# Query and key bias in the attention layer moved from the PSUM evacuation into the projection's matmul accumulation

A Trainium2 kernel in raw Bass, reviewed for correctness before it was run.

## The reference

~~~python
import numpy as np
import jax
import jax.numpy as jnp
def _softmax(x, axis=-1):
    return jax.nn.softmax(x, axis=axis)
def _gelu(x):
    return jax.nn.gelu(x, approximate=True)
def _silu(x):
    return jax.nn.silu(x)
def _sigmoid(x):
    return jax.nn.sigmoid(x)
def _layernorm(x, axis=-1, eps=1e-5):
    m = jnp.mean(x, axis=axis, keepdims=True)
    v = jnp.var(x, axis=axis, keepdims=True)
    return (x - m) / jnp.sqrt(v + eps)
def _scatter_add(tgt, idx, src, axis=0):
    return tgt.at[idx].add(src)
def _segment_sum(src, seg, n):
    return jax.ops.segment_sum(src, seg, n)
kernel_name = 'mk_conv_seq_d2_conv_nchw128_4f1c5e'
def setup_inputs(seed: int = 0):
    np.random.seed(seed)
    _w = jnp.asarray
    def _rec_inputs():
        import jax
        import jax.numpy as jnp
        _gk = jax.random.key(seed)
        x = -0.0005207 + 1.001 * jax.random.normal(jax.random.fold_in(_gk, 1), (4, 128, 64, 64), jnp.float32)
        return x
    x = _rec_inputs()
    def _L0_conv_setup():
        import jax, jax.numpy as jnp
        import numpy as np
        NUM_GROUPS = 32
        EPS = 1e-05
        def group_norm(x, w, b):
            B, C, H, W = x.shape
            xg = x.reshape(B, NUM_GROUPS, -1)
            mean = jnp.mean(xg, axis=-1, keepdims=True)
            var = jnp.var(xg, axis=-1, keepdims=True)
            h = ((xg - mean) * jax.lax.rsqrt(var + EPS)).reshape(B, C, H, W)
            return h * w[None, :, None, None] + b[None, :, None, None]
        key = jax.random.key(seed)
        ks = jax.random.split(key, 3)
        B, C, H, W = (4, 128, 64, 64)
        x = jax.random.normal(ks[0], (B, C, H, W), dtype=jnp.float32)
        norm_w = jnp.ones((C,), jnp.float32)
        norm_b = jnp.zeros((C,), jnp.float32)
        qkv_w = jax.random.normal(ks[1], (3 * C, C), dtype=jnp.float32) * C ** (-0.5)
        qkv_b = jnp.zeros((3 * C,), jnp.float32)
        proj_w = jax.random.normal(ks[2], (C, C), dtype=jnp.float32) * C ** (-0.5)
        proj_b = jnp.zeros((C,), jnp.float32)
        return {'x': x, 'norm_w': norm_w, 'norm_b': norm_b, 'qkv_w': qkv_w, 'qkv_b': qkv_b, 'proj_w': proj_w, 'proj_b': proj_b}
    _L0_conv_all = _L0_conv_setup()
    _L0_conv_in = {k: v for k, v in _L0_conv_all.items() if k in ('norm_w', 'norm_b', 'qkv_w', 'qkv_b', 'proj_w', 'proj_b', )}
    del _L0_conv_all
    def _L1_conv_setup():
        import jax, jax.numpy as jnp
        import numpy as np
        def conv2d(x, w, stride=1, padding=1):
            return jax.lax.conv_general_dilated(x, w, (stride, stride), [(padding, padding)] * 2, dimension_numbers=('NCHW', 'OIHW', 'NCHW'))
        def batchnorm(x, g, b, eps=1e-05):
            m = x.mean(axis=(0, 2, 3), keepdims=True)
            v = x.var(axis=(0, 2, 3), keepdims=True)
            return g[None, :, None, None] * (x - m) * jax.lax.rsqrt(v + eps) + b[None, :, None, None]
        def deform_conv(x, offset, w):
            B, C, H, W = x.shape
            N = 9
            xp = jnp.pad(x, ((0, 0), (0, 0), (1, 1), (1, 1)))
            Hp, Wp = (H + 2, W + 2)
            dn = jnp.arange(-1, 2, dtype=x.dtype)
            pn_x = jnp.repeat(dn, 3)
            pn_y = jnp.tile(dn, 3)
            off = offset.transpose(0, 2, 3, 1)
            px = jnp.arange(1, H + 1, dtype=x.dtype)[None, :, None, None] + pn_x + off[..., :N]
            py = jnp.arange(1, W + 1, dtype=x.dtype)[None, None, :, None] + pn_y + off[..., N:]
            px = jnp.clip(px, 0, Hp - 1)
            py = jnp.clip(py, 0, Wp - 1)
            fx = jnp.floor(jax.lax.stop_gradient(px))
            fy = jnp.floor(jax.lax.stop_gradient(py))
            x0 = jnp.clip(fx, 0, Hp - 1)
            x1 = jnp.clip(fx + 1, 0, Hp - 1)
            y0 = jnp.clip(fy, 0, Wp - 1)
            y1 = jnp.clip(fy + 1, 0, Wp - 1)
            xf = xp.reshape(B, C, Hp * Wp)
            def gather(ix, iy):
                idx = (ix * Wp + iy).astype(jnp.int32).reshape(B, 1, -1)
                return jnp.take_along_axis(xf, idx, axis=2).reshape(B, C, H, W, N)
            g_lt = ((1 + (x0 - px)) * (1 + (y0 - py)))[:, None]
            g_rb = ((1 - (x1 - px)) * (1 - (y1 - py)))[:, None]
            g_lb = ((1 + (x0 - px)) * (1 - (y1 - py)))[:, None]
            g_rt = ((1 - (x1 - px)) * (1 + (y0 - py)))[:, None]
            xo = g_lt * gather(x0, y0) + g_rb * gather(x1, y1) + g_lb * gather(x0, y1) + g_rt * gather(x1, y0)
            xo = xo.reshape(B, C, H, W, 3, 3).transpose(0, 1, 2, 4, 3, 5).reshape(B, C, H * 3, W * 3)
            return jax.lax.conv_general_dilated(xo, w, (3, 3), 'VALID', dimension_numbers=('NCHW', 'OIHW', 'NCHW'))
        key = jax.random.key(seed)
        ks = jax.random.split(key, 4)
        B, Cin, P, H, W = (16, 128, 128, 56, 56)
        return {'x': jax.random.normal(ks[0], (B, Cin, H, W), jnp.float32), 'w1': jax.random.normal(ks[1], (P, Cin, 3, 3), jnp.float32) * 0.05, 'g1': jnp.ones((P,), jnp.float32), 'b1': jnp.zeros((P,), jnp.float32), 'w_off': jax.random.normal(ks[2], (18, P, 3, 3), jnp.float32) * 0.01, 'b_off': jnp.zeros((18,), jnp.float32), 'w2': jax.random.normal(ks[3], (P, P, 3, 3), jnp.float32) * 0.05, 'g2': jnp.ones((P,), jnp.float32), 'b2': jnp.zeros((P,), jnp.float32)}
    _L1_conv_all = _L1_conv_setup()
    _L1_conv_in = {k: v for k, v in _L1_conv_all.items() if k in ('w1', 'g1', 'b1', 'w_off', 'b_off', 'w2', 'g2', 'b2', )}
    del _L1_conv_all
    return {
        "x": x,
        "L0_conv_norm_w": _L0_conv_in["norm_w"],
        "L0_conv_norm_b": _L0_conv_in["norm_b"],
        "L0_conv_qkv_w": _L0_conv_in["qkv_w"],
        "L0_conv_qkv_b": _L0_conv_in["qkv_b"],
        "L0_conv_proj_w": _L0_conv_in["proj_w"],
        "L0_conv_proj_b": _L0_conv_in["proj_b"],
        "L1_conv_w1": _L1_conv_in["w1"],
        "L1_conv_g1": _L1_conv_in["g1"],
        "L1_conv_b1": _L1_conv_in["b1"],
        "L1_conv_w_off": _L1_conv_in["w_off"],
        "L1_conv_b_off": _L1_conv_in["b_off"],
        "L1_conv_w2": _L1_conv_in["w2"],
        "L1_conv_g2": _L1_conv_in["g2"],
        "L1_conv_b2": _L1_conv_in["b2"],
    }
def reference(x, L0_conv_norm_w, L0_conv_norm_b, L0_conv_qkv_w, L0_conv_qkv_b, L0_conv_proj_w, L0_conv_proj_b, L1_conv_w1, L1_conv_g1, L1_conv_b1, L1_conv_w_off, L1_conv_b_off, L1_conv_w2, L1_conv_g2, L1_conv_b2):
    import jax
    import jax.numpy as jnp
    def _L0_conv_ref(x, norm_w, norm_b, qkv_w, qkv_b, proj_w, proj_b):
        import jax, jax.numpy as jnp
        import numpy as np
        NUM_GROUPS = 32
        EPS = 1e-05
        def group_norm(x, w, b):
            B, C, H, W = x.shape
            xg = x.reshape(B, NUM_GROUPS, -1)
            mean = jnp.mean(xg, axis=-1, keepdims=True)
            var = jnp.var(xg, axis=-1, keepdims=True)
            h = ((xg - mean) * jax.lax.rsqrt(var + EPS)).reshape(B, C, H, W)
            return h * w[None, :, None, None] + b[None, :, None, None]
        B, C, H, W = x.shape
        N = H * W
        scale = C ** (-0.5)
        h = group_norm(x, norm_w, norm_b)
        qkv = jnp.einsum('bchw,dc->bdhw', h, qkv_w) + qkv_b[None, :, None, None]
        q, k, v = jnp.split(qkv.reshape(B, 3 * C, N), 3, axis=1)
        attn = jax.nn.softmax(jnp.einsum('bcn,bcm->bnm', q, k) * scale, axis=-1)
        out = jnp.einsum('bnm,bcm->bcn', attn, v).reshape(B, C, H, W)
        out = jnp.einsum('bchw,dc->bdhw', out, proj_w) + proj_b[None, :, None, None]
        return x + out
    def _L1_conv_ref(x, w1, g1, b1, w_off, b_off, w2, g2, b2):
        import jax, jax.numpy as jnp
        import numpy as np
        def conv2d(x, w, stride=1, padding=1):
            return jax.lax.conv_general_dilated(x, w, (stride, stride), [(padding, padding)] * 2, dimension_numbers=('NCHW', 'OIHW', 'NCHW'))
        def batchnorm(x, g, b, eps=1e-05):
            m = x.mean(axis=(0, 2, 3), keepdims=True)
            v = x.var(axis=(0, 2, 3), keepdims=True)
            return g[None, :, None, None] * (x - m) * jax.lax.rsqrt(v + eps) + b[None, :, None, None]
        def deform_conv(x, offset, w):
            B, C, H, W = x.shape
            N = 9
            xp = jnp.pad(x, ((0, 0), (0, 0), (1, 1), (1, 1)))
            Hp, Wp = (H + 2, W + 2)
            dn = jnp.arange(-1, 2, dtype=x.dtype)
            pn_x = jnp.repeat(dn, 3)
            pn_y = jnp.tile(dn, 3)
            off = offset.transpose(0, 2, 3, 1)
            px = jnp.arange(1, H + 1, dtype=x.dtype)[None, :, None, None] + pn_x + off[..., :N]
            py = jnp.arange(1, W + 1, dtype=x.dtype)[None, None, :, None] + pn_y + off[..., N:]
            px = jnp.clip(px, 0, Hp - 1)
            py = jnp.clip(py, 0, Wp - 1)
            fx = jnp.floor(jax.lax.stop_gradient(px))
            fy = jnp.floor(jax.lax.stop_gradient(py))
            x0 = jnp.clip(fx, 0, Hp - 1)
            x1 = jnp.clip(fx + 1, 0, Hp - 1)
            y0 = jnp.clip(fy, 0, Wp - 1)
            y1 = jnp.clip(fy + 1, 0, Wp - 1)
            xf = xp.reshape(B, C, Hp * Wp)
            def gather(ix, iy):
                idx = (ix * Wp + iy).astype(jnp.int32).reshape(B, 1, -1)
                return jnp.take_along_axis(xf, idx, axis=2).reshape(B, C, H, W, N)
            g_lt = ((1 + (x0 - px)) * (1 + (y0 - py)))[:, None]
            g_rb = ((1 - (x1 - px)) * (1 - (y1 - py)))[:, None]
            g_lb = ((1 + (x0 - px)) * (1 - (y1 - py)))[:, None]
            g_rt = ((1 - (x1 - px)) * (1 + (y0 - py)))[:, None]
            xo = g_lt * gather(x0, y0) + g_rb * gather(x1, y1) + g_lb * gather(x0, y1) + g_rt * gather(x1, y0)
            xo = xo.reshape(B, C, H, W, 3, 3).transpose(0, 1, 2, 4, 3, 5).reshape(B, C, H * 3, W * 3)
            return jax.lax.conv_general_dilated(xo, w, (3, 3), 'VALID', dimension_numbers=('NCHW', 'OIHW', 'NCHW'))
        out = jax.nn.relu(batchnorm(conv2d(x, w1), g1, b1))
        offsets = conv2d(out, w_off) + b_off[None, :, None, None]
        out = batchnorm(deform_conv(out, offsets, w2), g2, b2)
        return jax.nn.relu(out + x)
    def _gn(v, G=32, eps=1e-5):
        B_, C_, H_, W_ = v.shape
        g = v.reshape(B_, G, C_ // G, H_, W_)
        m = jnp.mean(g, axis=(2, 3, 4), keepdims=True)
        s = jnp.var(g, axis=(2, 3, 4), keepdims=True)
        return ((g - m) / jnp.sqrt(s + eps)).reshape(v.shape)
    def _ln_c(v, eps=1e-6):
        m = jnp.mean(v, axis=1, keepdims=True)
        s = jnp.var(v, axis=1, keepdims=True)
        return (v - m) / jnp.sqrt(s + eps)
    def _ln_t(v, eps=1e-5):
        m = jnp.mean(v, axis=-1, keepdims=True)
        s = jnp.var(v, axis=-1, keepdims=True)
        return (v - m) / jnp.sqrt(s + eps)
    def _to_tokens(v):
        B_, C_, H_, W_ = v.shape
        return v.reshape(B_, C_, H_ * W_).transpose(0, 2, 1)
    def _from_tokens(t, like):
        B_, C_, H_, W_ = like.shape
        return t.transpose(0, 2, 1).reshape(B_, C_, H_, W_)
    x = _L0_conv_ref(x, L0_conv_norm_w, L0_conv_norm_b, L0_conv_qkv_w, L0_conv_qkv_b, L0_conv_proj_w, L0_conv_proj_b)
    x = _L1_conv_ref(x, L1_conv_w1, L1_conv_g1, L1_conv_b1, L1_conv_w_off, L1_conv_b_off, L1_conv_w2, L1_conv_g2, L1_conv_b2)
    return x
_drawn_inputs = setup_inputs
def setup_inputs(seed=0):
    import zlib
    import numpy as np
    out = dict(_drawn_inputs(seed))
    spreads = {'L0_conv_norm_w': (1.0, 0.2),
     'L0_conv_norm_b': (0.0, 0.1),
     'L0_conv_qkv_b': (0.0, 0.1),
     'L0_conv_proj_b': (0.0, 0.1),
     'L1_conv_g1': (1.0, 0.2),
     'L1_conv_b1': (0.0, 0.1),
     'L1_conv_b_off': (0.0, 0.1),
     'L1_conv_g2': (1.0, 0.2),
     'L1_conv_b2': (0.0, 0.1)}
    factors = {}
    for name, (base, spread) in spreads.items():
        noise = np.random.default_rng([zlib.crc32(name.encode()), seed]).standard_normal(out[name].shape)
        drawn = base * np.exp(spread * noise) if base else spread * noise
        out[name] = jnp.asarray(drawn.astype(out[name].dtype))
    for name, factor in factors.items():
        out[name] = (out[name] * factor).astype(out[name].dtype)
    return out
~~~

## The kernel before

This version passed the check below.

Parts that the change does not touch are left out, as marked.

~~~python
import concourse.bass as bass
from concourse import mybir
from contextlib import ExitStack
F32 = mybir.dt.float32
F16 = mybir.dt.float16
I32 = mybir.dt.int32
ALU = mybir.AluOpType
ACT = mybir.ActivationFunctionType
AX = mybir.AxisListType
B, C, HH, WW = 4, 128, 64, 64
N = HH * WW
NG_SIZE = C // 32
EPS = 1e-5
NCH = N // 512
SBQ = 256
NSB = N // SBQ
UPS = 8
GPS = N // 256
LAG = 3
PSCALE = 2.0 ** 14
TAPS = 9
NOFF = 2 * TAPS
WIN = 6
BLOCKS = WIN // 2
UNITS = 3 * BLOCKS
REACH = float(WIN // 2 - 1)
SHIFTS = (HH + WIN - 1) // WIN
GAP = WIN * (SHIFTS + 1)
HALF_TILES = 16
XT_WINDOWS = 2 * HALF_TILES + WIN - 1
ROWS = 2 * WIN * SHIFTS + (B - 1) * (HH + GAP) + GAP + 32 + XT_WINDOWS
TOP = WIN // 2
OPEN = 32
W_QKV, W_PROJ = 0, 3 * C
W_1 = W_PROJ + C
W_2 = W_1 + TAPS * C
W_OFF = W_2 + TAPS * C
W_MM = W_OFF + TAPS * NOFF
V_NW, V_NB, V_BQ, V_BK, V_BV, V_BP, V_G1, V_B1, V_G2, V_B2 = range(W_MM, W_MM + 10)
W_BOFF = W_MM + 10
W_ALL = W_BOFF + NOFF
K_ID, K_GRP, K_ONE, K_YC = 0, 128, 256, 384
K_JH = K_YC + TAPS
K_YI = K_JH + WIN
K_ALL = K_YI + WW
GN_STEPS = 9
L1_VAR1, L1_AB1, L1_MAX, L1_GT, L1_FLAG, L1_VAR2, L1_AB2 = 2, 5, 9, 11, 14, 16, 19
def build(nc, x, weights, consts, out):
    x1_dram = nc.dram_tensor("x1_scratch", [B, C, N], F32, kind="Internal").ap()
    xt_dram = nc.dram_tensor("xt_scratch", [ROWS * WW, 2 * C], F16, kind="Internal").ap()
    out = out.rearrange("b c h w -> b c (h w)")
    x = x.rearrange("b c h w -> b c (h w)")
    ctx = ExitStack()
    with ctx:
        def sem(name):
            return ctx.enter_context(nc.semaphore(name))
        def sb_in(scope, name, shape, dt):
            return scope.enter_context(nc.sbuf_tensor(name, shape, dt))
        WF = sb_in(ctx, "weights_f32", [128, W_ALL], F32)
        WH = sb_in(ctx, "weights_hi", [128, W_MM], F16)
        WL = sb_in(ctx, "weights_lo", [128, W_MM], F16)
        CN = sb_in(ctx, "constants", [128, K_ALL], F32)
        OW1 = sb_in(ctx, "offset_w_hi_lo", [128, TAPS, 2 * NOFF], F16)
        OW2 = sb_in(ctx, "offset_w_hi_zero", [128, TAPS, 2 * NOFF], F16)
        SM = sb_in(ctx, "small", [128, 64], F32)
        ZT = sb_in(ctx, "zeros_f16", [128, 768], F16)
        CNT = sb_in(ctx, "pass_counts", [1, 2], I32)
        ident = CN[:, K_ID:K_ID + 128]
        l0 = ExitStack()
        XIN = sb_in(l0, "x_image", [128, N], F32)
        HNh = sb_in(l0, "h_hi", [128, N], F16)
        HNl = sb_in(l0, "h_lo", [128, N], F16)
        Qh = sb_in(l0, "q_hi", [128, N], F16)
        Ql = sb_in(l0, "q_lo", [128, N], F16)
        Kh = sb_in(l0, "k_hi", [128, N], F16)
        Kl = sb_in(l0, "k_lo", [128, N], F16)
        Vh = sb_in(l0, "vT_hi", [128, N], F16)
        Vl = sb_in(l0, "vT_lo", [128, N], F16)
        P = sb_in(l0, "probs", [128, 2, 2, N], F32)
# ... lines 80 to 83 left out
        XR = sb_in(l0, "x_residual", [128, 2, SBQ], F32)
        XO = sb_in(l0, "x1_out", [128, 2, SBQ], F32)
        NM = sb_in(l0, "neg_max", [128, 2, 2, 4], F32)
        NMF = sb_in(l0, "neg_max_row", [128, 2, 2, 1], F32)
        LS = sb_in(l0, "chunk_sums", [128, 2, 2, 4], F32)
        AL = sb_in(l0, "chunk_rescale", [128, 2, 2, 4], F32)
        BE = sb_in(l0, "chunk_factor", [128, 2, 2, 4], F32)
        TS = sb_in(l0, "sum_scratch", [128, 2, 2, 6], F32)
        GATE = sb_in(l0, "pool_gate", [128, 4], F32)
# ... lines 93 to 95 left out
        Y = sb_in(l1, "y1_then_z", [128, B, N], F32)
        OFF = sb_in(l1, "offsets", [128, B * 32, NOFF], F32)
        PY = sb_in(l1, "sample_cols", [128, B * 32, TAPS], F32)
        BS = sb_in(l1, "bn_stats", [128, B * NCH, 6], F32)
        XS = sb_in(l1, "xt_stage", [128, 2, 4, 2 * C], F16)
        l1a = ExitStack()
        XC = sb_in(l1a, "x1_rows", [128, 4, 512], F32)
        PDh = sb_in(l1a, "padded_hi", [128, HH + 2, WW + 2], F16)
        PDl = sb_in(l1a, "padded_lo", [128, HH + 2, WW + 2], F16)
        HT = sb_in(l1a, "h1_rows", [128, 4, 512], F32)
        OE = sb_in(l1a, "offset_rows", [128, 2, 512], F32)
        OR = sb_in(l1a, "offset_parts", [128, B * 32, 2 * NOFF], F32)
        l1a.close()
        l1b = ExitStack()
        XT = sb_in(l1b, "xt_windows", [128, 2, 2, (XT_WINDOWS + 1) // 2, 2 * C], F16)
        HX = sb_in(l1b, "row_hats", [128, 2, HALF_TILES * TAPS, WIN], F32)
        DD = sb_in(l1b, "col_distance", [128, 2, TAPS, WW], F32)
        HY = sb_in(l1b, "col_hats", [128, 2, TAPS, WW], F32)
        SS = sb_in(l1b, "interp", [128, 2, TAPS, WIN, WW], F32)
# ... lines 115 to 120 left out
        FX = sb_in(l1c, "final", [128, 4 * B, N // 4], F32)
        l1c.close()
        l1.close()
        PS = ctx.enter_context(nc.psum_tensor("psum", [128, 8, 512], F32))
# ... lines 125 to 141 left out
        names = dict(
            gn="gn_steps", gp="gn_product", rs="gn_rstd", h32="h_affine", hh="h_hi_ready", hl="h_lo_ready",
            qkv="qkv_product", evh="qkv_hi_ready", evl="qkv_lo_ready",
            S="scores", mx="chunk_max", exp="chunk_exp", nm="row_max", al="rescale", bc="sum_steps",
# ... lines 146 to 157 left out
        def stored(eng, slot_sem, n):
            eng.wait_ge(slot_sem, n * 16 + OPEN)
        def vec(i):
            return WF[:, i:i + 1]
        block = ctx.enter_context(nc.Block())
        def product(eng, key, hid, q, tl, half, par, dx):
            after(eng, "hx", hid + 1)
            after(eng, "hy", q + 1)
            after(eng, "tt", (q - 1) * UNITS)
            hy = HY[:, par, 3 * dx:3 * dx + 3, None, :].to_broadcast([128, 3, WIN, WW])
            hx = HX[:, half, bass.ds(tl * TAPS + 3 * dx, 3), :].rearrange("p k j -> p (k j)")
            eng.tensor_tensor(SS[:, par, 3 * dx:3 * dx + 3, :, :], hy, hx[:, :, None].to_broadcast([128, 3 * WIN, WW]),
                              ALU.mult).then_inc(s[key], 1)
        @block.sync
        def _(sp):
            sp.dma_start(WF[:, :], weights).then_inc(s_w, 16)
            sp.dma_start(CN[:, :], consts).then_inc(s_k, 16)
            sp.dma_start(XIN[:, :], x[0]).then_inc(s_x, 16)
            sp.wait_ge(s_open, 1)
            sp.wait_ge(s_pz, 1)
            for i in range(B + 1):
                r0 = i * (HH + GAP)
                dst = xt_dram[r0 * WW:(r0 + GAP) * WW, :].rearrange("(p a b) c -> p a (b c)", p=128, b=3)
                sp.dma_start(dst, ZT[:, None, :].to_broadcast([128, GAP * WW // 384, 768])).then_inc(s_zf, 16)
            def superblocks(b):
                with sp.Fori(0, NSB // 2) as t:
                    for par in range(2):
                        after(sp, "x1", b * NSB + t * 2 + (par - 1))
                        sp.dma_start(XR[:, par, :], x[b, :, bass.ds(t * (2 * SBQ) + par * SBQ, SBQ)]).then_inc(s_xr[par], 16)
# ... lines 187 to 231 left out
            sp.wait_ge(s_fo, 4 * B * 16)
        @block.gpsimd
        def _(po):
            for k in s:
                po.sem_inc(s[k], OPEN)
            for k in s_xo + s_xs:
                po.sem_inc(k, OPEN)
            po.sem_inc(s_open, 1)
            po.memset(ZT[:, :], 0.0).then_inc(s_pz, 1)
            po.memset(OW2[:, :, :], 0.0).then_inc(s_pz, 1)
            po.memset(SM[:, 0:1], -0.5).then_inc(s_pz, 1)
            po.memset(SM[:, 1:2], 1.0).then_inc(s_pz, 1)
            po.wait_ge(s_pz, 4)
            with po.Fori(0, B) as b:
                after(po, "gn", b * GN_STEPS + 6)
                po.tensor_tensor(SM[:, 8:9], SM[:, 7:8], SM[:, 0:1], ALU.pow).then_inc(s["rs"], 1)
                with po.Fori(0, NSB // 2) as t:
                    for par in range(2):
                        for i in range(2):
                            v = b * (2 * NSB) + t * 4 + (2 * par + i)
                            after(po, "pp", v * 4)
                            after(po, "be", v + 1)
                            po.tensor_tensor(GATE[:, 0:4], BE[:, par, i, :], BE[:, par, i, :], ALU.mult)
                            for j in range(4):
                                pj = P[:, par, i, 1024 * j:1024 * j + 1024]
                                po.tensor_scalar(pj, pj, BE[:, par, i, j:j + 1], PSCALE, ALU.mult, ALU.mult).then_inc(s["pp"], 1)
            after(po, "x1", B * NSB)
            after(po, "pj", B * NSB)
            po.memset(OE[:, :, :], 0.0)
            for t in (PDh, PDl):
                po.memset(t[:, 0, :], 0.0)
                po.memset(t[:, HH + 1, :], 0.0)
                po.memset(t[:, 1:HH + 1, 0:1], 0.0)
                po.memset(t[:, 1:HH + 1, WW + 1:WW + 2], 0.0).then_inc(s_pz, 1)
            after(po, "l1", L1_VAR1)
            po.tensor_tensor(SM[:, 12:13], SM[:, 11:12], SM[:, 0:1], ALU.pow).then_inc(s["l1p"], 1)
# ... lines 268 to 272 left out
            def distance(q, tile, par):
                after(po, "hy", q - 1)
                py = PY[:, bass.ds(tile, 1), :].rearrange("p a k -> p (a k)")
                po.tensor_tensor(DD[:, par, :, :], CN[:, K_YI:K_YI + WW][:, None, :].to_broadcast([128, TAPS, WW]),
                                 py[:, :, None].to_broadcast([128, TAPS, WW]), ALU.subtract).then_inc(s["dd"], 1)
            def products(hid, q, tl, half, par):
                for dx in (1, 2):
                    product(po, "pq", hid, q, tl, half, par, dx)
            def row_distance(half, t0):
                po.tensor_tensor(HX[:, half, :, :].rearrange("p (t k) j -> p t k j", k=TAPS),
                                 CN[:, K_JH:K_JH + WIN][:, None, None, :].to_broadcast([128, HALF_TILES, TAPS, WIN]),
                                 OFF[:, bass.ds(t0, HALF_TILES), 0:TAPS][:, :, :, None].to_broadcast([128, HALF_TILES, TAPS, WIN]),
                                 ALU.subtract).then_inc(s["hd"], 1)
            with po.Fori(0, npass) as n:
                after(po, "pr", n * 128)
                row_distance(0, 0)
                distance(n * 128, 0, 0)
                distance(n * 128 + 1, 1, 1)
                def half_tiles(b, half, last):
                    hid, t0 = n * (2 * B) + b * 2 + half, b * 32 + half * HALF_TILES
                    q0 = n * 128 + t0
# ... lines 294 to 310 left out
        def _(act):
            act.wait_ge(s_open, 1)
            act.wait_ge(s_set, 1)
            act.activation(WH[:, :], WF[:, 0:W_MM], ACT.Copy).then_inc(s_wh, 1)
            def unit(b, sb, par, k, older, scores, late, values):
                if late:
                    par_, sb_ = (par, sb) if k else (1 - par, sb - 1)
                    i, j = divmod((k - 1) % UPS, 4)
                    U = b * (NSB * UPS) + sb * UPS + (k - 1)
# ... lines 320 to 324 left out
                    if j == 3:
                        V = b * (2 * NSB) + sb_ * 2 + i
                        after(act, "nm", V + 1)
                        act.activation(AL[:, par_, i, :], NM[:, par_, i, :], ACT.Exp, scale=-1.0,
                                       bias=NMF[:, par_, i, :]).then_inc(s["al"], 1)
                if values is not None:
                    back, g0 = values
                    for g in (g0, g0 + 1):
                        G = b * (NSB * GPS) + (sb - back) * GPS + g
                        after(act, "T", G + 1)
                        after(act, "av", G - 3)
                        act.activation(PTh[:, g % 4, :], PS[:, 4 + g % 2, :], ACT.Copy).then_inc(s["hi"], 1)
                    if g0 == 2 and older is not None:
                        attn_out(b, sb - 2, par)
            def attn_out(b, sb, par):
                after(act, "av", b * (NSB * GPS) + sb * GPS + GPS)
                act.activation(Oh[:, par, :], PS[:, 6 + par, 0:SBQ], ACT.Copy, scale=1.0 / PSCALE).then_inc(s["oh"], 1)
            def h_hi(b, c):
                if c == 0:
                    after(act, "qkv", b * 3 * NCH)
                after(act, "h32", b * NCH + (c + 1))
                act.activation(HNh[:, 512 * c:512 * c + 512], XIN[:, 512 * c:512 * c + 512], ACT.Copy).then_inc(s["hh"], 1)
            for c in range(NCH):
                h_hi(0, c)
            def image(b, more):
                after(act, "av", b * NSB * GPS)
                for u in range(3 * NCH):
                    c, kind = divmod(u, 3)
                    after(act, "qkv", b * (3 * NCH) + (u + 1))
                    dst = (Qh, Kh, Vh)[kind][:, 512 * c:512 * c + 512]
                    if kind == 2:
                        act.activation(dst, PS[:, u % 8, :], ACT.Copy).then_inc(s["evh"], 1)
                    else:
                        bias = SM[:, 2:3] if kind == 0 else vec(V_BK)
                        act.activation(dst, PS[:, u % 8, :], ACT.Identity, bias=bias).then_inc(s["evh"], 1)
                schedule(act, b, unit, next_norm(more, hi=lambda c: h_hi(b + 1, c)))
                attn_out(b, NSB - 1, (NSB - 1) % 2)
            with act.Fori(0, B - 1) as b:
                image(b, True)
            image(B - 1, False)
            after(act, "x1", B * NSB)
            after(act, "pj", B * NSB)
            act.wait_ge(s_pz, 6)
            def conv1_out(m, bank):
                after(act, "cv", m + 1)
                act.activation(Y[:, :, :].rearrange("p b n -> p (b n)")[:, bass.ds(m * 512, 512)], PS[:, bank, :],
                               ACT.Copy).then_inc(s["ye"], 1)
            def conv1_image(b, first):
                for rb in range(NCH):
                    act.wait_ge(s_xc[rb % 4], (b * 2 + (rb // 4 + 1)) * 16)
                    after(act, "cv", b * NCH + (min(rb + 2, NCH) - NCH))
                    act.activation(PDh[:, 1 + 8 * rb:9 + 8 * rb, 1:WW + 1],
                                   XC[:, rb % 4, :].rearrange("p (r w) -> p r w", w=WW), ACT.Copy).then_inc(s["chi"], 1)
                    if rb >= 2 or not first:
                        conv1_out(b * NCH + (rb - 2), (rb - 2) % 4)
# ... lines 380 to 386 left out
            def h1_staged(m, par):
                after(act, "xt", m + 1)
                act.wait_ge(s_xs[par], (m - par) * 8 + OPEN)
                src = PS[:, 4 + par, :].rearrange("p (t c) -> p t c", c=C)
                act.activation(XS[:, par, :, 0:C], src, ACT.Copy).then_inc(s["xth"], 1)
            def offset_rows(m, par):
                after(act, "of", m + 1)
                after(act, "ot", m - 1)
                act.activation(OE[0:2 * NOFF, par, :], PS[0:2 * NOFF, par, :], ACT.Copy).then_inc(s["oe"], 1)
            def offset_pixels(m, par):
                after(act, "ot", m + 1)
                src = PS[:, 2 + par, :].rearrange("p (t k) -> p t k", t=4)[:, :, 0:2 * NOFF]
                act.activation(OR[:, bass.ds(m * 4, 4), :], src, ACT.Copy).then_inc(s["oc"], 1)
            def offset_image(b, rbs, first):
                for rb in rbs:
                    n = b * NCH + rb
                    if rb < NCH:
                        after(act, "hp", n - 3)
                        after(act, "xt", n - 3)
                        ys = Y[:, bass.ds(b, 1), 512 * rb:512 * rb + 512].rearrange("p a n -> p (a n)")
                        act.activation(HT[:, rb % 4, :], ys, ACT.Relu, scale=SM[:, 13:14], bias=SM[:, 15:16]).then_inc(s["hA"], 1)
                    if rb < NCH + 2 and (rb >= 2 or not first):
                        h1_staged(n - 2, rb % 2)
# ... lines 410 to 427 left out
            def col_hat(q, par):
                after(act, "ab", q + 1)
                after(act, "pr", q - 1)
                after(act, "pq", q * 2 - 2)
                act.activation(HY[:, par, :, :], DD[:, par, :, :], ACT.Relu, scale=-1.0, bias=1.0).then_inc(s["hy"], 1)
            def row_abs(hid, half):
                after(act, "hd", hid + 1)
                act.activation(HX[:, half, :, :], HX[:, half, :, :], ACT.Abs, bias=SM[:, 31:32]).then_inc(s["hb"], 1)
            def row_hat(hid, half):
                after(act, "hb", hid + 1)
                act.activation(HX[:, half, :, :], HX[:, half, :, :], ACT.Relu, scale=-1.0, bias=1.0).then_inc(s["hx"], 1)
            with act.Fori(0, npass) as n:
                after(act, "dsh", n + B * NCH)
# ... lines 441 to 444 left out
                def tile(b, half, q, tl, par, cur, prev, nxt):
                    for v in range(UNITS):
                        if cur:
                            after(act, "tt", q * UNITS + (v + 1))
                            after(act, "mm", q * UNITS + (v - 2))
                            act.activation(STh[:, v % 3, :], PS[:, v % 3, 0:384], ACT.Copy).then_inc(s["th"], 1)
                        if nxt and v == 0:
                            col_abs(q + 1, 1 - par)
# ... lines 453 to 461 left out
            after(act, "l1", L1_AB2)
            for i in range(4 * B):
                after(act, "fr", i + 1)
                act.activation(FX[:, i, :], FX[:, i, :], ACT.Relu, bias=SM[:, 25:26]).then_inc(s["fa"], 1)
        @block.vector
        def _(ve):
            step = [0]
            def link(ins):
                step[0] += 1
                ins.then_inc(s_set, 1)
                ve.wait_ge(s_set, step[0])
            ve.wait_ge(s_open, 1)
            ve.wait_ge(s_w, 16)
            link(ve.tensor_scalar(WF[:, 0:C], WF[:, 0:C], float(C) ** -0.5, None, ALU.mult))
            link(ve.tensor_scalar(SM[:, 2:3], vec(V_BQ), float(C) ** -0.5, None, ALU.mult))
            ve.wait_ge(s_wh, 1)
            link(ve.tensor_tensor(WL[:, :], WF[:, 0:W_MM], WH[:, :], ALU.subtract))
            ve.wait_ge(s_pz, 4)
            oh = WH[:, W_OFF:W_MM].rearrange("p (k o) -> p k o", k=TAPS)
            ol = WL[:, W_OFF:W_MM].rearrange("p (k o) -> p k o", k=TAPS)
            link(ve.tensor_copy(OW1[:, :, 0:NOFF], oh))
            link(ve.tensor_copy(OW1[:, :, NOFF:2 * NOFF], ol))
            link(ve.tensor_copy(OW2[:, :, 0:NOFF], oh))
            ve.wait_ge(s_bp, 1)
            ve.tensor_tensor(SM[:, 3:4], PS[:, 7, 0:1], vec(V_BP), ALU.add).then_inc(s_ws, 1)
            ve.wait_ge(s_ws, 1)
            def beta(b, sb, par, i):
                V = b * (2 * NSB) + sb * 2 + i
                after(ve, "al", V + 1)
                t = TS[:, par, i, :]
                ve.tensor_tensor(t[:, 0:4], AL[:, par, i, :], LS[:, par, i, :], ALU.mult).then_inc(s["bc"], 1)
                after(ve, "bc", V * 3 + 1)
                ve.reduce_sum(t[:, 4:5], t[:, 0:4], AX.X).then_inc(s["bc"], 1)
                after(ve, "bc", V * 3 + 2)
                ve.reciprocal(t[:, 5:6], t[:, 4:5]).then_inc(s["bc"], 1)
                after(ve, "bc", V * 3 + 3)
                ve.tensor_scalar(BE[:, par, i, :], AL[:, par, i, :], t[:, 5:6], None, ALU.mult).then_inc(s["be"], 1)
            def attn_out(b, sb, par):
                after(ve, "oh", b * NSB + sb + 1)
                ve.scalar_tensor_tensor(Ol[:, par, :], PS[:, 6 + par, 0:SBQ], 1.0 / PSCALE, Oh[:, par, :],
                                        ALU.mult, ALU.subtract).then_inc(s["ol"], 1)
            def x1_out(b, sb, half_sb, par):
                after(ve, "pj", b * NSB + sb + 1)
                ve.wait_ge(s_xr[par], (b * (NSB // 2) + half_sb + 1) * 16)
                stored(ve, s_xo[par], b * (NSB // 2) + half_sb)
                ve.scalar_tensor_tensor(XO[:, par, :], PS[:, 6 + par, SBQ:2 * SBQ], SM[:, 3:4], XR[:, par, :],
                                        ALU.add, ALU.add).then_inc(s["x1"], 1)
            def unit(b, sb, par, k, older, scores, late, values):
                if scores:
                    i, j = divmod(k, 4)
                    U = b * (NSB * UPS) + sb * UPS + k
                    after(ve, "S", U + 1)
                    sc = PS[:, 2 * (k % 2):2 * (k % 2) + 2, :].rearrange("p a n -> p (a n)")
                    ve.tensor_reduce(NM[:, par, i, j:j + 1], sc, AX.X, ALU.max, negate=True).then_inc(s["mx"], 1)
                    if j == 3:
                        after(ve, "mx", U + 1)
                        ve.tensor_reduce(NMF[:, par, i, :], NM[:, par, i, :], AX.X, ALU.min).then_inc(s["nm"], 1)
                if values is not None:
                    back, g0 = values
                    for g in (g0, g0 + 1):
                        G = b * (NSB * GPS) + (sb - back) * GPS + g
                        after(ve, "hi", G + 1)
                        ve.tensor_tensor(PTl[:, g % 4, :], PS[:, 4 + g % 2, :], PTh[:, g % 4, :], ALU.subtract).then_inc(s["lo"], 1)
                        if g == g0:
                            row_factors(b, sb, par, k, late)
# ... lines 527 to 543 left out
            def gn_channel(b):
# ... lines 545 to 548 left out
                after(ve, "gn", g0 + 2)
                ve.scalar_tensor_tensor(SM[:, 5:6], SM[:, 4:5], SM[:, 4:5], SM[:, 5:6], ALU.mult, ALU.add).then_inc(s["gn"], 1)
            def gn_group(b):
                g0 = b * GN_STEPS
                after(ve, "gp", b + 1)
                ve.tensor_copy(SM[:, 9:11], PS[:, 0, 0:2]).then_inc(s["gn"], 1)
                after(ve, "gn", g0 + 4)
                ve.scalar_tensor_tensor(SM[:, 6:7], SM[:, 9:10], SM[:, 9:10], SM[:, 10:11], ALU.mult, ALU.subtract).then_inc(s["gn"], 1)
                after(ve, "gn", g0 + 5)
                ve.tensor_scalar(SM[:, 7:8], SM[:, 6:7], -1.0, EPS, ALU.mult, ALU.add).then_inc(s["gn"], 1)
            def gn_affine(b):
                g0 = b * GN_STEPS
                after(ve, "rs", b + 1)
                ve.tensor_tensor(SM[:, 16:17], SM[:, 8:9], vec(V_NW), ALU.mult).then_inc(s["gn"], 1)
                after(ve, "gn", g0 + 7)
                ve.tensor_tensor(SM[:, 17:18], SM[:, 9:10], SM[:, 16:17], ALU.mult).then_inc(s["gn"], 1)
                after(ve, "gn", g0 + 8)
                ve.tensor_tensor(SM[:, 18:19], vec(V_NB), SM[:, 17:18], ALU.subtract).then_inc(s["gn"], 1)
                after(ve, "gn", g0 + 9)
            def h_affine(b, c):
                xc = XIN[:, 512 * c:512 * c + 512]
                ve.tensor_scalar(xc, xc, SM[:, 16:17], SM[:, 18:19], ALU.mult, ALU.add).then_inc(s["h32"], 1)
            def h_lo(b, c):
                after(ve, "hh", b * NCH + (c + 1))
                sl = slice(512 * c, 512 * c + 512)
                ve.tensor_tensor(HNl[:, sl], XIN[:, sl], HNh[:, sl], ALU.subtract).then_inc(s["hl"], 1)
            for c in range(NCH):
                gn_stats(0, c)
            gn_channel(0)
            gn_group(0)
            gn_affine(0)
            for c in range(NCH + 1):
                if c < NCH:
                    h_affine(0, c)
                if c:
                    h_lo(0, c - 1)
            def image(b, more):
                for u in range(3 * NCH):
                    c, kind = divmod(u, 3)
                    sl = slice(512 * c, 512 * c + 512)
                    after(ve, "evh", b * (3 * NCH) + (u + 1))
                    hi, lo = ((Qh, Ql), (Kh, Kl), (Vh, Vl))[kind]
                    if kind == 2:
                        ve.tensor_tensor(lo[:, sl], PS[:, u % 8, :], hi[:, sl], ALU.subtract).then_inc(s["evl"], 1)
                    else:
                        bias = SM[:, 2:3] if kind == 0 else vec(V_BK)
                        ve.scalar_tensor_tensor(lo[:, sl], PS[:, u % 8, :], bias, hi[:, sl], ALU.add, ALU.subtract).then_inc(s["evl"], 1)
                schedule(ve, b, unit, next_norm(more, stats=lambda c: gn_stats(b + 1, c), channel=lambda: gn_channel(b + 1),
                                                group=lambda: gn_group(b + 1), affine=lambda: gn_affine(b + 1),
                                                h32=lambda c: h_affine(b + 1, c), lo=lambda c: h_lo(b + 1, c)))
                attn_out(b, NSB - 1, (NSB - 1) % 2)
                x1_out(b, NSB - 1, NSB // 2 - 1, (NSB - 1) % 2)
            with ve.Fori(0, B - 1) as b:
                image(b, True)
            image(B - 1, False)
            ve.wait_ge(s_pz, 6)
            def conv1_stats(m, bank):
                after(ve, "ye", m + 1)
                bs = BS[:, bass.ds(m, 1), :].rearrange("p a n -> p (a n)")
                ve.bn_stats(bs, PS[:, bank, :]).then_inc(s["bs"], 1)
            def conv1_image(b, first):
                for rb in range(NCH):
                    after(ve, "chi", b * NCH + (rb + 1))
                    w = (slice(None), slice(1 + 8 * rb, 9 + 8 * rb), slice(1, WW + 1))
                    ve.tensor_tensor(PDl[w], XC[:, rb % 4, :].rearrange("p (r w) -> p r w", w=WW), PDh[w],
                                     ALU.subtract).then_inc(s["clo"], 1)
                    if rb >= 2 or not first:
                        conv1_stats(b * NCH + (rb - 2), (rb - 2) % 4)
# ... lines 617 to 637 left out
            def h1_split(b, rbs, first):
                for rb in rbs:
                    n = b * NCH + rb
                    if rb < NCH:
# ... lines 642 to 646 left out
                        after(ve, "dsh", n + 1)
                        ve.tensor_tensor(PDl[w], ht, PDh[w], ALU.subtract).then_inc(s["hp"], 1)
                    if rb >= 2 or not first:
                        after(ve, "xth", n - 1)
# ... lines 651 to 680 left out
            with ve.Fori(0, npass) as n:
# ... lines 682 to 685 left out
                def tile(b, half, q, tl, par, cur, prev, nxt):
                    t0 = b * 32 + half * HALF_TILES
                    c0 = b * NCH + half * (NCH // 2)
                    for v in range(UNITS):
                        if cur:
                            after(ve, "th", q * UNITS + (v + 1))
                            ve.tensor_tensor(STl[:, v % 3, :], PS[:, v % 3, 0:384], STh[:, v % 3, :],
                                             ALU.subtract).then_inc(s["tl"], 1)
                        if prev and v == 2:
                            sampled_lo(q - 1, 2)
# ... lines 696 to 703 left out
                        if prev and v == 6:
                            after(ve, "c2", q * 3)
                            yz = yflat[:, bass.ds((t0 + (tl - 1)) * 128, 128)]
                            ve.tensor_tensor(yz, PS[:, 7 - par, 0:128], yz, ALU.add).then_inc(s["z"], 1)
                        if nxt != True and cur and v in (1, 4, 7):
                            z_stats(c0 + v // 3, t0 + 4 * (v // 3 + 1))
# ... lines 710 to 714 left out
                after(ve, "hx", n * (2 * B) + 2 * B)
                ve.tensor_scalar(SM[:, 31:32], SM[:, 31:32], float(WIN), None, ALU.add).then_inc(s["dsh"], 1)
                after(ve, "dsh", n + (B * NCH + 1))
            after(ve, "bs", (npass + 1) * (B * NCH))
            ve.tensor_copy(SM[:, 41:42], BS[:, B * NCH - 1, 1:2])
            norm(L1_VAR2, 20, vec(V_G2), vec(V_B2), 2)
            assert lstep[0] == L1_AB2
            for i in range(4 * B):
                ve.wait_ge(s_fx[i // 4], 64)
                ve.scalar_tensor_tensor(FX[:, i, :], Y[:, i // 4, 1024 * (i % 4):1024 * (i % 4) + 1024], SM[:, 23:24],
                                        FX[:, i, :], ALU.mult, ALU.add).then_inc(s["fr"], 1)
        @block.tensor
        def _(pe):
            def three(dst, lh, ll, rh, rl, start, stop):
                pe.matmul(dst, lh, rh, start=start, stop=False)
                pe.matmul(dst, lh, rl, start=False, stop=False)
                return pe.matmul(dst, ll, rh, start=False, stop=stop)
            pe.wait_ge(s_open, 1)
            pe.wait_ge(s_w, 16)
            pe.wait_ge(s_k, 16)
            pe.matmul(PS[:, 7, 0:1], WF[:, W_PROJ:W_PROJ + C], vec(V_BV), start=True, stop=True).then_inc(s_bp, 1)
            pe.wait_ge(s_ws, 1)
            def project(b, sb, par):
                after(pe, "ol", b * NSB + sb + 1)
                wp = slice(W_PROJ, W_PROJ + C)
                three(PS[:, 6 + par, SBQ:2 * SBQ], WH[:, wp], WL[:, wp], Oh[:, par, :], Ol[:, par, :], True, True).then_inc(s["pj"], 1)
            def values(b, sb, par, g):
                G = b * (NSB * GPS) + sb * GPS + g
                after(pe, "lo", G + 1)
                if g == 0:
                    after(pe, "x1", b * NSB + sb - 1)
                for mm in range(2):
                    m = slice(256 * g + 128 * mm, 256 * g + 128 * mm + 128)
                    r = slice(256 * mm, 256 * mm + 256)
                    last = three(PS[:, 6 + par, 0:SBQ], Vh[:, m], Vl[:, m], PTh[:, g % 4, r], PTl[:, g % 4, r],
                                 g == 0 and mm == 0, g == GPS - 1 and mm == 1)
                last.then_inc(s["av"], 1)
            def transposes(b, sb, par, g):
                G = b * (NSB * GPS) + sb * GPS + g
# ... lines 754 to 756 left out
                for mm in range(2):
                    for i in range(2):
                        m = 256 * g + 128 * mm
                        last = pe.transpose(PS[:, 4 + g % 2, 256 * mm + 128 * i:256 * mm + 128 * i + 128],
                                            P[:, par, i, m:m + 128], ident)
                last.then_inc(s["T"], 1)
            def unit(b, sb, par, k, older, scores, late, vals):
                if scores:
                    i, j = divmod(k, 4)
                    U = b * (NSB * UPS) + sb * UPS + k
                    after(pe, "exp", U - 1)
                    qs = bass.ds(sb * SBQ + 128 * i, 128)
                    for e in range(2):
                        dst = PS[:, 2 * (k % 2) + e, :]
                        ks = slice(1024 * j + 512 * e, 1024 * j + 512 * e + 512)
                        last = three(dst, Qh[:, qs], Ql[:, qs], Kh[:, ks], Kl[:, ks], True, True)
                    last.then_inc(s["S"], 1)
                if vals is not None:
                    back, g0 = vals
# ... lines 776 to 783 left out
            def group_means(b):
                after(pe, "exp", b * NSB * UPS)
                after(pe, "gn", b * GN_STEPS + 3)
                pe.matmul(PS[:, 0, 0:2], CN[:, K_GRP:K_GRP + 128], SM[:, 4:6], start=True, stop=True).then_inc(s["gp"], 1)
            group_means(0)
            def image(b, more):
                after(pe, "gn", b * GN_STEPS + 4)
                for u in range(3 * NCH):
                    c, kind = divmod(u, 3)
                    if u == 4:
                        after(pe, "lo", b * NSB * GPS)
                    if u == 6:
                        after(pe, "x1", b * NSB)
                    if kind == 0:
                        after(pe, "hl", b * NCH + (c + 1))
                    if u >= 8:
                        after(pe, "evl", b * (3 * NCH) + (u - 7))
                    cs = slice(512 * c, 512 * c + 512)
                    if kind < 2:
                        w = slice(kind * C, kind * C + C)
                        last = three(PS[:, u % 8, :], WH[:, w], WL[:, w], HNh[:, cs], HNl[:, cs], True, True)
                    else:
                        w = slice(2 * C, 3 * C)
                        for i in range(4):
                            m = slice(512 * c + 128 * i, 512 * c + 128 * i + 128)
                            last = three(PS[:, u % 8, 128 * i:128 * i + 128], HNh[:, m], HNl[:, m], WH[:, w], WL[:, w], True, True)
                    last.then_inc(s["qkv"], 1)
                after(pe, "evl", (b + 1) * (3 * NCH))
                schedule(pe, b, unit, next_norm(more, means=lambda: group_means(b + 1)))
                for g in (GPS - 2, GPS - 1):
                    values(b, NSB - 1, (NSB - 1) % 2, g)
                project(b, NSB - 1, (NSB - 1) % 2)
            with pe.Fori(0, B - 1) as b:
# ... lines 817 to 819 left out
            with pe.Fori(0, B) as b:
                for rb in range(NCH):
# ... lines 822 to 824 left out
                    for k in range(TAPS):
# ... lines 826 to 828 left out
                        last = three(PS[:, rb % 4, :].rearrange("p (r w) -> p r w", w=WW), WH[:, w], WL[:, w], PDh[win], PDl[win], k == 0, k == TAPS - 1)
                    last.then_inc(s["cv"], 1)
            after(pe, "ye", B * NCH)
            after(pe, "bs", B * NCH)
            def offset_image(b, rbs, first):
                for rb in rbs:
                    n = b * NCH + rb
                    if rb < NCH:
                        after(pe, "hA", n + 1)
                        after(pe, "xe", n - 1)
                        for t in range(4):
                            tt = slice(128 * t, 128 * t + 128)
                            last = pe.transpose(PS[:, 4 + rb % 2, tt], HT[:, rb % 4, tt], ident)
                        last.then_inc(s["xt"], 1)
                        after(pe, "hp", b * NCH + min(rb + 2, NCH))
                        after(pe, "oe", n - 1)
# ... lines 845 to 915 left out
SEAM = 2
# ... lines 917 to 971 left out
def kernel(**inputs):
# ... lines 973 to 979 left out
            a["L1_conv_g1"], a["L1_conv_b1"], a["L1_conv_g2"], a["L1_conv_b2"]]
    weights = np.concatenate(
        [a["L0_conv_qkv_w"].T, a["L0_conv_proj_w"].T, taps(a["L1_conv_w1"]), taps(a["L1_conv_w2"]), taps(a["L1_conv_w_off"]),
         np.stack(cols, axis=1), np.broadcast_to(a["L1_conv_b_off"][None, :], (C, NOFF))], axis=1)
    p = np.arange(128)
    consts = np.zeros((128, K_ALL), np.float32)
    consts[:, K_ID:K_ID + 128] = np.eye(128)
    consts[:, K_GRP:K_GRP + 128] = (p[:, None] // NG_SIZE == p[None, :] // NG_SIZE) / NG_SIZE
    consts[:, K_ONE:K_ONE + 128] = 1.0
    consts[:, K_YC:K_YC + TAPS] = (p % WW)[:, None] + (np.arange(TAPS) % 3 - 1)[None, :]
    consts[:, K_JH:K_JH + WIN] = np.arange(WIN)[None, :] - (WIN // 2 - 1) - (p // WW)[:, None]
    consts[:, K_YI:K_YI + WW] = np.arange(WW)[None, :]
    arrays = {"x": np.ascontiguousarray(a["x"]), "weights": np.ascontiguousarray(weights), "consts": consts}
    nc = bacc.Bacc("TRN2", target_bir_lowering=False, num_devices=1)
    aps = {k: nc.dram_tensor(k, v.shape, F32, kind="ExternalInput").ap() for k, v in arrays.items()}
    out = nc.dram_tensor("out", (B, C, HH, WW), F32, kind="ExternalOutput").ap()
    build(nc, aps["x"], aps["weights"], aps["consts"], out)
    r = run(nc, [arrays], core_ids=[0])
    return r.results[0]["out"]
~~~

## The change

The q and k biases are now added on TensorE instead of while ScalarE and VectorE evacuate the projection. A 33-row fp16 operand carries the high half of the bias in row 0 and the low half in row 32, with zeros between. Multiplied by a tile of ones, it opens each q or k accumulation group. ScalarE then evacuates every projection bank with a plain Copy and VectorE with a plain subtract, so q, k and v share one path.

~~~diff
--- before.py
+++ after.py
@@ -29,8 +29,9 @@
 HALF_TILES = 16
 XT_WINDOWS = 2 * HALF_TILES + WIN - 1
 ROWS = 2 * WIN * SHIFTS + (B - 1) * (HH + GAP) + GAP + 32 + XT_WINDOWS
 TOP = WIN // 2
+LO_ROW = 32
 OPEN = 32
 W_QKV, W_PROJ = 0, 3 * C
 W_1 = W_PROJ + C
 W_2 = W_1 + TAPS * C
@@ -44,9 +45,9 @@
 K_YI = K_JH + WIN
 K_ALL = K_YI + WW
 GN_STEPS = 9
 L1_VAR1, L1_AB1, L1_MAX, L1_GT, L1_FLAG, L1_VAR2, L1_AB2 = 2, 5, 9, 11, 14, 16, 19
-def build(nc, x, weights, consts, out):
+def build(nc, x, weights, consts, qk_bias, out):
     x1_dram = nc.dram_tensor("x1_scratch", [B, C, N], F32, kind="Internal").ap()
     xt_dram = nc.dram_tensor("xt_scratch", [ROWS * WW, 2 * C], F16, kind="Internal").ap()
     out = out.rearrange("b c h w -> b c (h w)")
     x = x.rearrange("b c h w -> b c (h w)")
@@ -63,8 +64,12 @@
         OW1 = sb_in(ctx, "offset_w_hi_lo", [128, TAPS, 2 * NOFF], F16)
         OW2 = sb_in(ctx, "offset_w_hi_zero", [128, TAPS, 2 * NOFF], F16)
         SM = sb_in(ctx, "small", [128, 64], F32)
         ZT = sb_in(ctx, "zeros_f16", [128, 768], F16)
+        QB = sb_in(ctx, "qk_bias_f32", [LO_ROW + 1, 2 * C], F32)
+        QBh = sb_in(ctx, "qk_bias_hi", [LO_ROW + 1, 2 * C], F16)
+        QBr = sb_in(ctx, "qk_bias_rows", [LO_ROW + 1, 2 * C], F16)
+        ONE = sb_in(ctx, "ones_f16", [LO_ROW + 1, 512], F16)
         CNT = sb_in(ctx, "pass_counts", [1, 2], I32)
         ident = CN[:, K_ID:K_ID + 128]
         l0 = ExitStack()
         XIN = sb_in(l0, "x_image", [128, N], F32)
@@ -170,8 +175,9 @@
                               ALU.mult).then_inc(s[key], 1)
         @block.sync
         def _(sp):
             sp.dma_start(WF[:, :], weights).then_inc(s_w, 16)
+            sp.dma_start(QB[:, :], qk_bias).then_inc(s_w, 16)
             sp.dma_start(CN[:, :], consts).then_inc(s_k, 16)
             sp.dma_start(XIN[:, :], x[0]).then_inc(s_x, 16)
             sp.wait_ge(s_open, 1)
             sp.wait_ge(s_pz, 1)
@@ -240,9 +246,11 @@
             po.memset(ZT[:, :], 0.0).then_inc(s_pz, 1)
             po.memset(OW2[:, :, :], 0.0).then_inc(s_pz, 1)
             po.memset(SM[:, 0:1], -0.5).then_inc(s_pz, 1)
             po.memset(SM[:, 1:2], 1.0).then_inc(s_pz, 1)
-            po.wait_ge(s_pz, 4)
+            po.memset(QBr[:, :], 0.0).then_inc(s_pz, 1)
+            po.memset(ONE[:, :], 1.0).then_inc(s_pz, 1)
+            po.wait_ge(s_pz, 6)
             with po.Fori(0, B) as b:
                 after(po, "gn", b * GN_STEPS + 6)
                 po.tensor_tensor(SM[:, 8:9], SM[:, 7:8], SM[:, 0:1], ALU.pow).then_inc(s["rs"], 1)
                 with po.Fori(0, NSB // 2) as t:
@@ -351,21 +359,17 @@
                 for u in range(3 * NCH):
                     c, kind = divmod(u, 3)
                     after(act, "qkv", b * (3 * NCH) + (u + 1))
                     dst = (Qh, Kh, Vh)[kind][:, 512 * c:512 * c + 512]
-                    if kind == 2:
-                        act.activation(dst, PS[:, u % 8, :], ACT.Copy).then_inc(s["evh"], 1)
-                    else:
-                        bias = SM[:, 2:3] if kind == 0 else vec(V_BK)
-                        act.activation(dst, PS[:, u % 8, :], ACT.Identity, bias=bias).then_inc(s["evh"], 1)
+                    act.activation(dst, PS[:, u % 8, :], ACT.Copy).then_inc(s["evh"], 1)
                 schedule(act, b, unit, next_norm(more, hi=lambda c: h_hi(b + 1, c)))
                 attn_out(b, NSB - 1, (NSB - 1) % 2)
             with act.Fori(0, B - 1) as b:
                 image(b, True)
             image(B - 1, False)
             after(act, "x1", B * NSB)
             after(act, "pj", B * NSB)
-            act.wait_ge(s_pz, 6)
+            act.wait_ge(s_pz, 8)
             def conv1_out(m, bank):
                 after(act, "cv", m + 1)
                 act.activation(Y[:, :, :].rearrange("p b n -> p (b n)")[:, bass.ds(m * 512, 512)], PS[:, bank, :],
                                ACT.Copy).then_inc(s["ye"], 1)
@@ -470,16 +474,19 @@
                 step[0] += 1
                 ins.then_inc(s_set, 1)
                 ve.wait_ge(s_set, step[0])
             ve.wait_ge(s_open, 1)
-            ve.wait_ge(s_w, 16)
+            ve.wait_ge(s_w, 32)
             link(ve.tensor_scalar(WF[:, 0:C], WF[:, 0:C], float(C) ** -0.5, None, ALU.mult))
-            link(ve.tensor_scalar(SM[:, 2:3], vec(V_BQ), float(C) ** -0.5, None, ALU.mult))
+            link(ve.tensor_scalar(QB[:, 0:C], QB[:, 0:C], float(C) ** -0.5, None, ALU.mult))
+            link(ve.tensor_copy(QBh[:, :], QB[:, :]))
             ve.wait_ge(s_wh, 1)
             link(ve.tensor_tensor(WL[:, :], WF[:, 0:W_MM], WH[:, :], ALU.subtract))
-            ve.wait_ge(s_pz, 4)
+            ve.wait_ge(s_pz, 6)
             oh = WH[:, W_OFF:W_MM].rearrange("p (k o) -> p k o", k=TAPS)
             ol = WL[:, W_OFF:W_MM].rearrange("p (k o) -> p k o", k=TAPS)
+            link(ve.tensor_copy(QBr[0:1, :], QBh[0:1, :]))
+            link(ve.tensor_tensor(QBr[LO_ROW:, :], QB[LO_ROW:, :], QBh[LO_ROW:, :], ALU.subtract))
             link(ve.tensor_copy(OW1[:, :, 0:NOFF], oh))
             link(ve.tensor_copy(OW1[:, :, NOFF:2 * NOFF], ol))
             link(ve.tensor_copy(OW2[:, :, 0:NOFF], oh))
             ve.wait_ge(s_bp, 1)
@@ -587,22 +594,18 @@
                     c, kind = divmod(u, 3)
                     sl = slice(512 * c, 512 * c + 512)
                     after(ve, "evh", b * (3 * NCH) + (u + 1))
                     hi, lo = ((Qh, Ql), (Kh, Kl), (Vh, Vl))[kind]
-                    if kind == 2:
-                        ve.tensor_tensor(lo[:, sl], PS[:, u % 8, :], hi[:, sl], ALU.subtract).then_inc(s["evl"], 1)
-                    else:
-                        bias = SM[:, 2:3] if kind == 0 else vec(V_BK)
-                        ve.scalar_tensor_tensor(lo[:, sl], PS[:, u % 8, :], bias, hi[:, sl], ALU.add, ALU.subtract).then_inc(s["evl"], 1)
+                    ve.tensor_tensor(lo[:, sl], PS[:, u % 8, :], hi[:, sl], ALU.subtract).then_inc(s["evl"], 1)
                 schedule(ve, b, unit, next_norm(more, stats=lambda c: gn_stats(b + 1, c), channel=lambda: gn_channel(b + 1),
                                                 group=lambda: gn_group(b + 1), affine=lambda: gn_affine(b + 1),
                                                 h32=lambda c: h_affine(b + 1, c), lo=lambda c: h_lo(b + 1, c)))
                 attn_out(b, NSB - 1, (NSB - 1) % 2)
                 x1_out(b, NSB - 1, NSB // 2 - 1, (NSB - 1) % 2)
             with ve.Fori(0, B - 1) as b:
                 image(b, True)
             image(B - 1, False)
-            ve.wait_ge(s_pz, 6)
+            ve.wait_ge(s_pz, 8)
             def conv1_stats(m, bank):
                 after(ve, "ye", m + 1)
                 bs = BS[:, bass.ds(m, 1), :].rearrange("p a n -> p (a n)")
                 ve.bn_stats(bs, PS[:, bank, :]).then_inc(s["bs"], 1)
@@ -729,9 +732,9 @@
                 pe.matmul(dst, lh, rh, start=start, stop=False)
                 pe.matmul(dst, lh, rl, start=False, stop=False)
                 return pe.matmul(dst, ll, rh, start=False, stop=stop)
             pe.wait_ge(s_open, 1)
-            pe.wait_ge(s_w, 16)
+            pe.wait_ge(s_w, 32)
             pe.wait_ge(s_k, 16)
             pe.matmul(PS[:, 7, 0:1], WF[:, W_PROJ:W_PROJ + C], vec(V_BV), start=True, stop=True).then_inc(s_bp, 1)
             pe.wait_ge(s_ws, 1)
             def project(b, sb, par):
@@ -800,9 +803,10 @@
                         after(pe, "evl", b * (3 * NCH) + (u - 7))
                     cs = slice(512 * c, 512 * c + 512)
                     if kind < 2:
                         w = slice(kind * C, kind * C + C)
-                        last = three(PS[:, u % 8, :], WH[:, w], WL[:, w], HNh[:, cs], HNl[:, cs], True, True)
+                        pe.matmul(PS[:, u % 8, :], QBr[:, w], ONE[:, :], start=True, stop=False)
+                        last = three(PS[:, u % 8, :], WH[:, w], WL[:, w], HNh[:, cs], HNl[:, cs], False, True)
                     else:
                         w = slice(2 * C, 3 * C)
                         for i in range(4):
                             m = slice(512 * c + 128 * i, 512 * c + 128 * i + 128)
@@ -988,11 +992,12 @@
     consts[:, K_ONE:K_ONE + 128] = 1.0
     consts[:, K_YC:K_YC + TAPS] = (p % WW)[:, None] + (np.arange(TAPS) % 3 - 1)[None, :]
     consts[:, K_JH:K_JH + WIN] = np.arange(WIN)[None, :] - (WIN // 2 - 1) - (p // WW)[:, None]
     consts[:, K_YI:K_YI + WW] = np.arange(WW)[None, :]
-    arrays = {"x": np.ascontiguousarray(a["x"]), "weights": np.ascontiguousarray(weights), "consts": consts}
+    qk_bias = np.broadcast_to(a["L0_conv_qkv_b"][None, :2 * C], (LO_ROW + 1, 2 * C))
+    arrays = {"qk_bias": np.ascontiguousarray(qk_bias), "x": np.ascontiguousarray(a["x"]), "weights": np.ascontiguousarray(weights), "consts": consts}
     nc = bacc.Bacc("TRN2", target_bir_lowering=False, num_devices=1)
     aps = {k: nc.dram_tensor(k, v.shape, F32, kind="ExternalInput").ap() for k, v in arrays.items()}
     out = nc.dram_tensor("out", (B, C, HH, WW), F32, kind="ExternalOutput").ap()
-    build(nc, aps["x"], aps["weights"], aps["consts"], out)
+    build(nc, aps["x"], aps["weights"], aps["consts"], aps["qk_bias"], out)
     r = run(nc, [arrays], core_ids=[0])
     return r.results[0]["out"]
~~~

## The check

The check is the build for the chip, then a run in the instruction-level simulator with its race detector on. The run must end, and the outputs must be finite and agree with the reference within bounds. The ways it can end:

A. it passes
B. a data race: two accesses to the same memory (SBUF, PSUM or DRAM) that nothing orders, a PSUM bank conflict among them
C. a semaphore race: a wait that different increments can meet, or an increment or clear that is not ordered with a wait and can change what the wait sees
D. deadlock or hang: instructions wait on each other for ever, whether the build finds the cycle, the simulator stops, or the run times out
E. NaN or inf turns up in an output or on the way
F. wrong values: finite, but they differ from the reference by more than the check allows
G. a read of memory that was never written or still holds another tile's data, or an access out of bounds
H. the build refuses the kernel: no space, an operand or instruction that the hardware rules do not allow, or a check of the builder such as low-precision accumulation
I. the chip stops the program with an error

## The review, before the run

**PSUM accumulation.** For `kind < 2`, `pe.matmul(PS[:, u % 8, :], QBr[:, w], ONE[:, :], start=True, stop=False)` covers all 128 partitions and 512 columns. Every written-bit of the bank is therefore cleared and set again. `three(..., False, True)` then passes `start=False` to its first product, so all three products add to the bias. The v path keeps its own starts.

The bias matmul stands below the waits that free the bank: `lo` at u=4, `x1` at u=6, `evl` from u=8, and `gn` + 4 before the loop. It therefore cannot overwrite a bank early. Only `last` increments `qkv`, so there are still 24 increments per image.

**QBr.** Pool zeroes all 33 rows. VectorE writes row 0 and then row 32 after `ve.wait_ge(s_pz, 6)`. PE first reads it after `pe.wait_ge(s_ws, 1)`, and that increment follows every `link`. Nothing writes it later, and it lives in the outer scope.

**ONE.** It is the sixth Pool memset. VectorE waits for 6 before it raises `s_ws`, so PE's read is ordered through VectorE.

**QB and QBh.** The DMA fills all 33×256 elements of `QB`. The scale, the fp16 copy and the subtraction are `link`ed in that order. Row 32 is scaled along with row 0, so its low half is the residual of the same number. Row 32 is a legal start, and both SBUF inputs of the subtraction start there.

**s_w.** Two DMAs now give 32. Both visible waits, on VectorE and PE, ask for 32, so neither can pass on a mixture of partial completions.

**s_pz.** Six startup memsets plus two padding increments make 8. The early waits on Pool and VectorE became 6. The later ones on ScalarE and VectorE became 8. The padding memsets come after the whole attention loop in Pool's order and cannot meet the early 6. Sync's wait for 1 still means `ZT`.

**s_set.** ScalarE waits for 1, which is still the scaling of `WF`. The later steps are counted by `link` itself.

**Deadlock.** VectorE waits on ScalarE (`s_wh`), Pool (`s_pz`) and PE (`s_bp`). None of the three needs a later VectorE step to get there.

**Layout.** `qkv_b[:2C]` is q then k, matching `slice(kind * C, kind * C + C)`. Both matmul operands have 33 partitions from 0. `SM[:, 2:3]` is no longer written, and both of its visible readers are gone.

**Numerics.** A scaled q bias is near 0.01. Its fp16 remainder is at most about 4e-6, kept in subnormal steps of 6e-8, as `WL` already does. Zero rows 1 to 31 add nothing. Evacuation splits the same sum as before.

**Engine rules.** The new VectorE subtract has one PSUM input and one SBUF input, and ScalarE's Copy was already used for v.

**Space.** The new tensors cost 1024 + 512 + 512 + 1024 = 3072 bytes per partition throughout. The permanent tensors were about 28.9 KB.
- Attention adds about 162 KB, estimating the buffers not shown, for roughly 194 KB after the change.
- The interpolation phase has 84.2 KB of shared layer-1 tensors and 82.7 KB of visible window tensors.
- The unseen transposed and sampled buffers there are probably 9 to 14 KB, so that phase comes to about 208 to 212.7 KB.
- The Trainium skill's page on SBUF gives about 208 KiB usable on trn2, which is 212,992 bytes. It fits, with little room at the upper estimate.

**Least trust:** the allocation in the interpolation phase, because some declarations are not shown. Second is any unshown wait on `s_pz` or `s_w` with an old count. PE's convolution reads should still be ordered behind the padding through the `chi` and `clo` writers, which wait for 8.

Chances: A 87%, B 2%, C 1%, D 1%, E 1%, F 2%, G 1%, H 5%, I 0%.

Forecast: A

## The result

The version passed the check.

## Which parts matter

Each of these was run through the same check:

- the change without its part at lines 244 to 367 (from `po.wait_ge(s_pz, 4)`) of the kernel before: deadlocked ("DeadlockException: Deadlock detected! / simulate(): machine quiescent with 19 timeline(s) still parked — deadlock: /   core 0 I-1468: parked on SemWait { wait: SyncWait { sync_type: semaphore, id: 130, ant_name: Some("h_affine"), wait_mode: sem_ge_imm, wait_value: Some(33), wait_reg: None }, receive_overhead_ns: 8 }")
- the change without its part at lines 474 to 595 (from `ve.wait_ge(s_w, 16)`) of the kernel before: failed with a semaphore race ("SemaphoreRace: DVE (I-5027) waits for semaphore $100 weights_loaded >= 16, which can be met by SP (I-52) (incremented it to 16) and also by SP (I-53) (incremented it to 32): on hardware the wait may pass after either.")
- the change without its part at lines 604 to 733 (from `ve.wait_ge(s_pz, 6)`) of the kernel before: failed with a semaphore race ("SemaphoreRace: PE (I-8517) waits for semaphore $100 weights_loaded >= 16, which can be met by SP (I-52) (incremented it to 16) and also by SP (I-53) (incremented it to 32): on hardware the wait may pass after either.")

## Why

**The bias opens the group and nothing reopens it.** For q and k the code issues `pe.matmul(PS[:, u % 8, :], QBr[:, w], ONE[:, :], start=True, stop=False)` and then `three(..., False, True)`. The first matmul covers 128 partitions and 512 columns, which is the whole bank. As the Trainium skill's page on PSUM has it, a first matmul clears the written-bits of its bank and overwrites, and later ones without the flag add. Had `True` stayed as the first flag of `three`, its first product would on a chip have overwritten the bias, giving finite but wrong q and k (not run).

**The bank is free first.** The new matmul stands below `after(pe, "lo", ...)`, `after(pe, "x1", ...)` and `after(pe, "evl", b * (3 * NCH) + (u - 7))`. Above the last of these it could have overwritten a bank that VectorE was still evacuating (not run). `last.then_inc(s["qkv"], 1)` still raises `qkv` once per `u`, so the counts of `evh` and `evl` are unchanged.

**Two DMAs share `s_w`.** `WF` and `QB` each add 16. VectorE and PE now wait for 32, which needs both. The two runs that each left one of these waits at 16 failed with a semaphore race, first on DVE and then on PE. The tool says the wait "may pass after either" DMA.

**Six start-up memsets.** VectorE waits at `ve.wait_ge(s_pz, 6)` before its two writes into `QBr`. Pool supplies six increments before its first wait on `gn`.

The run without the Pool and ScalarE part shows the cycle:
- VectorE still waits for 6. That wait stands before `s_ws`, before `gn_stats` and before `h_affine`.
- Pool raises only 4, then enters its loop at `after(po, "gn", b * GN_STEPS + 6)`.
- The next increments of `s_pz` are the padding memsets after that loop.
- So VectorE waits for Pool's padding, and Pool waits for VectorE's group-norm steps.

The parked instruction the tool names waits for `h_affine` at 33, which fits the first `h32` increment above `OPEN`. The visible code for it is ScalarE's `h_hi`, a victim downstream.

**`QBr` and `ONE` reach PE in order.** VectorE's writes are `link`ed, and it starts the increment of `s_ws` only afterwards. PE waits for `s_ws` before any projection. `ONE` has no direct wait on PE. It is covered because VectorE has already waited for all six memsets.

**The contraction has only two live rows.** Row 0 holds the high half, row 32 the low half, and the memset makes rows 1 to 31 zero. Without that memset those rows would be unwritten and would enter the product (not run apart from the deadlock above, which stops earlier). The bias is broadcast to all 33 rows, so both inputs of the subtraction start at partition 32.

**The numbers stay close.** The q half of `QB` is scaled as `WF[:, 0:C]` is. The bias is split in two halves, then the biased sum is split by Copy and subtract.

**Not settled.** The runs do not isolate the late waits raised from 6 to 8. In each run that kept an old one, another fault came first or the program stopped earlier. No run isolates the PE part. That the tensors fit is known only from the build accepting the kernel; the margin is not shown.

## On a chip

Most low halves of the biases are small enough to be fp16 subnormals (a k bias above 0.25 can leave a normal one); whether TensorE on the chip keeps them as the simulator does rests on nothing shown, and the loss would be a few 1e-6 on the scaled q bias and up to about 3e-5 on a k bias near 0.1. The accumulation onto a start matmul rests on the written-bit behaviour that the Trainium skill's page on PSUM reports as measured on trn2.

## The review in hindsight

The forecast of A was right. Three steps decided it, and the runs with a part left out bear two of them out. The step "Two DMAs now give 32. Both visible waits, on VectorE and PE, ask for 32" is exactly where two of those runs raced. The step "Six startup memsets plus two padding increments make 8", with the remark that the padding memsets come after Pool's attention loop, is what the deadlocked run turns on. The third, that `three(..., False, True)` adds to the bias, was not isolated by a run.

There are two small gaps. The numerics work out only the q bias; the k bias is not scaled, and its remainder is up to about 3e-5 for a value near 0.1, still harmless here. The space argument ended in an estimate close to the limit, which the lines shown could not close and the build did.

## What to carry to other kernels

When a second DMA that can be in flight together with the first is put on its semaphore, raise every wait that either of them can meet to the new total: a single such wait left at the old count is a semaphore race even if the code around it needs only the first transfer. When increments are added at the front of a counted semaphore, recount every wait on it, early and late, and check that enough increments for the early ones come before the producer's own first wait on another engine, or the next ones may lie behind a loop that needs the waiter. When a term is moved into a matmul accumulation, only the first matmul of that accumulation group may carry the start flag, no other start matmul may reach the same bank and quadrants while the group is open, and the first must stand below the waits that free the bank.
